# A change to a kernel

A Trainium2 kernel in raw Bass. Each change is traced through the code before it is run; then its result is given, and at the end why.

## The inputs

From the reference program:

~~~python
kernel_name = 'mk_cond_seq_d1_seqx_r2_b22e02'
~~~

The reference program's inputs, by name, type and shape:

~~~text
x: float32 [2, 2048, 576]
cond_1152: float32 [2, 576]
L0_cond_W_qkv: float32 [576, 1728]
L0_cond_b_qkv: float32 [1728]
L0_cond_W_proj: float32 [576, 576]
L0_cond_b_proj: float32 [576]
L0_cond_W_fc1: float32 [576, 2304]
L0_cond_b_fc1: float32 [2304]
L0_cond_W_fc2: float32 [2304, 576]
L0_cond_b_fc2: float32 [576]
L0_cond_W_ada: float32 [576, 3456]
L0_cond_b_ada: float32 [3456]
~~~

## The kernel

This version passes the check below. Parts that the changes do not touch are left out, as marked.

~~~python
from contextlib import ExitStack
import numpy as np
import concourse.bass as bass
from concourse import mybir
F = mybir.dt.float32
R = mybir.dt.float32r
ALU = mybir.AluOpType
ACT = mybir.ActivationFunctionType
AX = mybir.AxisListType
B = 2
L = 2048
C = 576
H = 16
D = 36
# ... lines 15 to 17 left out
SCALE = float(D) ** -0.5
CH = 512
# ... lines 20 to 23 left out
HALF = C // 2
VW = D + 1
NH = B * H
# ... lines 27 to 29 left out
class Scope:
# ... lines 31 to 34 left out
    def ps(self, name, shape):
        return self.ctx.enter_context(self.nc.psum_tensor(f"{self.tag}_{name}", shape, F))
# ... lines 37 to 42 left out
    for kt in range(4):
# ... lines 44 to 47 left out
    for kt in range(4):
        out += [(hh[:, kt, ts], wh[:, kt, ws]), (hh[:, kt, ts], wl[:, kt, ws]), (lo[:, kt, ts], wh[:, kt, ws])]
    return out + [(hh[:, 4, ts], wm[:, ws]), (hh[:, 4, ts], wr[:, ws])]
class GatedWeights:
# ... lines 52 to 73 left out
    def gate(self, e, kt, stg, gt):
        w = stg[kt % 2]
        e.wait_ge(self.ld[kt % 2], (16, 16, 32, 32, 64)[kt])
        e.tensor_tensor(w[:, :], w[:, :], gt[:, self.b, :], ALU.mult).then_inc(self.g, 1)
# ... lines 78 to 87 left out
class Prefetch:
    def __init__(self, S, stg, gt, w, ah, al):
# ... lines 90 to 93 left out
        self.rr = S.sb("rr", [80, HCH, CH], R)
        self.sel = S.sb("sel", [80, KT, 128], R)
        self.gb = S.sb("gb", [128, 2, C])
        self.oi = S.sb("oi", [128, KT, CH])
# ... lines 98 to 101 left out
        self.s_who, self.s_sel, self.s_bc, self.s_gb = S.sem("who"), S.sem("sel"), S.sem("bc"), S.sem("gb")
        self.s_a, self.s_x, self.s_xg = S.sems("a", 2), S.sems("x", 2), S.sem("xg")
        self.s_ta, self.s_u, self.s_ah, self.s_al = S.sem("ta"), S.sem("u"), S.sem("ah"), S.sem("al")
        self.s_rz = S.sem("rz")
        self.s_si, self.s_rc, self.s_rh, self.s_rl, self.s_rr = (S.sem("si"), S.sem("rc"), S.sem("rh"), S.sem("rl"),
                                                                 S.sem("rr"))
# ... lines 108 to 120 left out
    def load_tokens(self, e, c, oi, ot):
        cols = slice(c * CH, (c + 1) * CH)
        e.dma_start(oi[:, 0:4, :], ot[0:512, cols].rearrange("(k p) t -> p k t", p=128)).then_inc(self.s_a[c % 2], 16)
        for r in (0, 64):
            e.dma_start(oi[r:r + 64, 4, :], ot[512:C, cols]).then_inc(self.s_a[c % 2], 16)
# ... lines 126 to 128 left out
    def place(self, e, b, c):
        e.wait_ge(self.s_rl, b + 1)
        rows = slice(c * H, (c + 1) * H)
        e.dma_start(self.rr[0:H, c, :].bitcast(F), self.rh[rows, :].bitcast(F)).then_inc(self.s_rr, 16)
        e.dma_start(self.rr[64:64 + H, c, :].bitcast(F), self.rl[rows, :].bitcast(F)).then_inc(self.s_rr, 16)
class LastTile:
    def __init__(self, src, bias, tf, th, tl, mm, s_mm, s_tf, s_tl, s_qo):
        self.src, self.bias, self.tf, self.th, self.tl = src, bias, tf, th, tl
        self.mm, self.s_mm, self.s_tf, self.s_tl, self.s_qo = mm, s_mm, s_tf, s_tl, s_qo
    def evict(self, e):
        e.wait_ge(self.s_mm, self.mm)
        e.wait_ge(self.s_qo, 32 * (NCH * 5 - 1))
        e.activation(self.tf, self.src, ACT.Identity, bias=self.bias)
        e.activation(self.th[:, :], self.src, ACT.Identity, bias=self.bias).then_inc(self.s_tf, 1)
# ... lines 143 to 153 left out
class LastBlock:
# ... lines 155 to 172 left out
    def store(self, e, ot, sm):
        e.wait_ge(self.s_oc, self.n)
        e.dma_start(ot[C - D:C, T - 512:T], self.oc[0:D, :]).then_inc(self.s_o, 16)
        e.dma_start(sm[H - 1:H, T - 512:T], self.oc[D:D + 1, :]).then_inc(self.s_o, 16)
class Ahead:
    def __init__(self, S, hh, hl, b1, new, kf):
        self.hh, self.hl, self.b1 = hh, hl, b1
        self.oi = S.sb("oi", [128, KT, CH])
# ... lines 181 to 183 left out
        G = FF // 6
# ... lines 185 to 189 left out
        g, kt = divmod(j, KT)
# ... lines 191 to 197 left out
        g, kt = divmod(j, KT)
# ... lines 199 to 229 left out
def program(nc, x, cond, W_qkv, b_qkv, W_proj, b_proj, W_fc1, b_fc1, W_fc2, b_fc2, W_ada, b_ada, out):
    xf = x.rearrange("b l c -> (b l) c")
    of = out.rearrange("b l c -> (b l) c")
    def dram(name, shape):
        return nc.dram_tensor(name, shape, F, kind="Internal").ap()
# ... lines 235 to 245 left out
    with ExitStack() as top:
        P = Scope(nc, top, "g", top)
        ident = P.sb("ident", [128, 128])
# ... lines 249 to 252 left out
        with ExitStack() as late:
            with ExitStack() as both:
                Q = Scope(nc, both, "q", top)
# ... lines 256 to 259 left out
                mx = Q.sb("mx", [128, 16, 4])
                hh0 = Q.sb("hh0", [128, KT, CH], R)
                lo0 = Q.sb("lo0", [128, 4, CH], R)
                nm = Q.sb("nm", [128, 16])
                mh = Q.sb("mh", [16, 128], R)
# ... lines 265 to 281 left out
                with ExitStack() as last:
# ... lines 283 to 286 left out
                    N = Ahead(Scope(nc, late, "n", top, "right"), [hh0, ah0], [lo0, al0],
# ... lines 288 to 294 left out
def phase_qkv(nc, A, ident, adaT, eps, bq, sc, qs0, ks0, qs1, ks1, hh0, lo0, mx, nm, mh, ml, gd, xf, cond, W_ada,
# ... lines 296 to 315 left out
    row = A.sb("row", [2, 640])
    sp = [A.ps(f"sp{i}", [128, 512]) for i in range(2)]
    xn = A.sb("xn", [128, 4, 640])
    st = A.sb("st", [128, 4, 2, 6])
# ... lines 320 to 329 left out
    pt = [pt0, A.ps("pt1", [128, 512])]
# ... lines 331 to 334 left out
    s_cond, s_ident, s_cz = A.sem("cond"), A.sem("ident"), A.sem("cz")
    s_ct, s_sc, s_am0, s_row0 = A.sem("ct"), A.sem("sc"), A.sem("am0"), A.sem("row0")
    s_vhi, s_vlo, s_qhi, s_qlo = A.sem("vhi"), A.sem("vlo"), A.sem("qhi"), A.sem("qlo")
    s_q0, s_q1, s_s, s_mx = A.sem("q0"), A.sem("q1"), A.sem("s"), A.sem("mx")
    s_nm, s_mt, s_mh, s_m = A.sem("nm"), A.sem("mt"), A.sem("mh"), A.sem("m")
    s_bv, s_bn, s_st, s_sd, s_rs, s_xn = (A.sem("bv"), A.sem("bn"), A.sem("st"), A.sem("sd"), A.sem("rs"),
# ... lines 341 to 357 left out
    def high(e, kt, cols, stg, s_w, s_hi):
        e.wait_ge(s_w[kt], (2 if cols is QK else 1) * (16 if kt < 4 else 32))
# ... lines 360 to 375 left out
    def last(c, kind, n):
# ... lines 377 to 394 left out
    def sync(e):
# ... lines 396 to 446 left out
        def first_loads():
# ... lines 448 to 450 left out
            for dst, src, f0, n, r in rows_of(qs0, ks0, qkh, qkl, 0, C):
                e.dma_start(dst[r:r + n, :].bitcast(F), src[f0:f0 + n, 0:L]).then_inc(s_q0, 16)
        def second_loads():
# ... lines 454 to 456 left out
            for dst, src, f0, n, r in rows_of(qs1, ks1, qkh, qkl, D, C + D):
                e.dma_start(dst[r:r + n, :].bitcast(F), src[f0:f0 + n, 0:L]).then_inc(s_q1, 16)
        def max_rows():
            e.wait_ge(s_mh, 1)
            e.dma_start(qs0[108:109, :].bitcast(F), mh[:, :].bitcast(F)).then_inc(s_m, 16)
            e.wait_ge(s_mh, 2)
# ... lines 463 to 509 left out
    def tensor(e):
# ... lines 511 to 540 left out
        def score_max(n):
            h, k = divmod(n, 64)
            qb, k4, q, kk = k // 4, k % 4, (qs0, qs1)[h], (ks0, ks1)[h]
            if n < 2:
                e.wait_ge(s_row, 12)
                e.wait_ge(s_q0, 128)
            else:
                e.wait_ge(s_mx, n - 1)
            if n == 64:
                e.wait_ge(s_mh, 2)
                e.wait_ge(s_q1, 144)
            e.matmul(sp[n % 2][:, :], q[0:108, qb * 128:qb * 128 + 128], kk[0:108, k4 * 512:k4 * 512 + 512],
                     start=True, stop=True).then_inc(s_s, 1)
        def max_rows():
            e.wait_ge(s_nm, 1)
            e.transpose(sp[0][0:16, 0:128], nm[:, :], ident[:, :]).then_inc(s_mt, 1)
# ... lines 557 to 568 left out
        def first_products():
            pairs = [passes_t(wh, wl, wm, wr, hh[0], lo[0], slice(2 * C + u % 2 * HALF, 2 * C + (u % 2 + 1) * HALF),
                              slice(u // 2 * 128, u // 2 * 128 + 128)) for u in range(4)]
            for kt in range(KT):
# ... lines 573 to 579 left out
                for u in range(4):
                    for k in (3 * kt, 3 * kt + 1):
                        w, a = pairs[u][k]
# ... lines 583 to 587 left out
                if kt < 4:
                    e.wait_ge(s_lo, kt + 1)
                    for u in range(4):
                        w, a = pairs[u][3 * kt + 2]
                        e.matmul(pm[u][:, 0:HALF], w, a, start=False, stop=False)
        def idle(n):
            for _ in range(n):
                e.transpose(sp[1][:, 0:128], ident[:, :], ident[:, :])
# ... lines 596 to 606 left out
        def turn_modulation():
            e.wait_ge(s_row0, 7)
            for kt in range(KT):
                ins = e.transpose(sp[0][:, kt * 66:kt * 66 + 66], row0[:, kt * 128:kt * 128 + 128], ident[0:66, 0:66])
# ... lines 611 to 614 left out
        for kt in range(KT):
            ins = e.transpose(cT[:, kt, :], row[:, kt * 128:kt * 128 + 128], ident[0:2, 0:2])
# ... lines 617 to 624 left out
        for c in range(NCH):
            h, l = hh[c % 2], lo[c % 2]
            for k, (kind, n) in enumerate(steps(c)):
                if kind == "qk":
                    vi, p = mod_step(c, n)
                    if vi is not None:
                        modulation(vi, p)
                for m in maxima(c, kind, n):
                    score_max(m)
# ... lines 634 to 639 left out
                elif kind == "qk":
                    product(c, 8 + n, passes(wh, wl, wm, wr, h, l, slice(n * 128, n * 128 + 128), slice(0, CH)),
                            pm[(c * UN + 8 + n) % 4][:, :])
                else:
                    for n2 in range(2):
                        u = 2 * n + n2
                        product(c, u, passes_t(wh, wl, wm, wr, h, l, slice(2 * C + n2 * HALF, 2 * C + (n2 + 1) * HALF),
                                               slice(n * 128, n * 128 + 128)), pm[(c * UN + u) % 4][:, 0:HALF])
# ... lines 648 to 650 left out
    def vector(e):
        def prepare(c, n):
            i = c % 2
            if n < 2:
# ... lines 655 to 657 left out
                for t in range(2 * n, 2 * n + 2):
                    for g in range(2):
                        e.bn_stats(st[:, t, g, :], xin[i][:, t, g * HALF:(g + 1) * HALF]).then_inc(s_bn, 1)
            if n == 1:
                for t in range(4):
                    e.wait_ge(s_bn, 8 * c + 2 * t + 2)
                    e.bn_aggr(mv[:, t, :], st[:, t, :, :]).then_inc(s_st, 1)
                e.wait_ge(s_sd, c + 1)
                e.reciprocal(rs[:, :], sd[:, :]).then_inc(s_rs, 1)
            elif n in (2, 3):
                e.wait_ge(s_rs, c + 1)
                for t in range(2 * n - 4, 2 * n - 2):
                    for a, z, d in ((0, C, 0), (512, C, C)):
                        ins = e.tensor_scalar(xn[:, t, d:d + z - a], xin[i][:, t, a:z], mv[:, t, 0:1], rs[:, t:t + 1],
                                              ALU.subtract, ALU.mult)
# ... lines 673 to 690 left out
        def modulation(vi, p):
            v = VS[vi]
            if p == 3:
# ... lines 694 to 699 left out
                for j in range(2):
                    e.tensor_tensor(row[:, j * HALF:(j + 1) * HALF], sp[j][64 * j:64 * j + 2, 0:HALF],
# ... lines 702 to 704 left out
            elif p == 9 and v in (3, 4):
                e.wait_ge(s_tr, vi)
                e.tensor_scalar(adaT[:, v, :, :].rearrange("p k b -> p (k b)"), sp[0][:, 0:10],
                                1.0 if v == 4 else 0.0, None, ALU.add).then_inc(s_ad, 1)
        def first_modulation():
# ... lines 710 to 715 left out
            turned = sp[0][:, 0:66 * KT].rearrange("p (k r) -> p k r", r=66)
            for v in range(2):
                e.tensor_scalar(adaT[:, v, :, :], turned[:, :, 64 * v:64 * v + 2], 1.0 if v else 0.0, None,
# ... lines 719 to 728 left out
        e.tensor_tensor(sc[:, :, :], cT[:, :, :], rc[:, :, :], ALU.mult).then_inc(s_sc, 1)
# ... lines 730 to 734 left out
        for kt in range(KT):
            low(e, kt, V, sv, s_vhi, s_vlo)
            prepare(0, 5 + kt)
        for c in range(NCH):
            for k, (kind, n) in enumerate(steps(c)):
                if kind == "qk":
                    vi, p = mod_step(c, n)
                    if vi is not None:
                        modulation(vi, p)
                for m in maxima(c, kind, n):
                    e.wait_ge(s_s, m + 1)
# ... lines 746 to 748 left out
                    e.tensor_reduce(mx[:, k4, m % 4:m % 4 + 1], sp[m % 2][:, :], AX.X, ALU.max).then_inc(s_mx, 1)
                if (c, kind, n) == (NCH - 1, "v", 2):
                    e.wait_ge(s_mx, 64)
                    e.tensor_reduce(nm[:, :], mx[:, :, :], AX.X, ALU.max, negate=True).then_inc(s_nm, 1)
                elif (c, kind, n) == (NCH - 1, "qk", 0):
                    e.wait_ge(s_mt, 1)
                    e.tensor_copy(mh[:, :], sp[0][0:16, 0:128]).then_inc(s_mh, 1)
                    e.wait_ge(s_mh, 1)
                    e.tensor_tensor(ml[:, :], sp[0][0:16, 0:128], mh[:, :].bitcast(F), ALU.subtract).then_inc(s_mh, 1)
                if kind == "qk" and not last(c, kind, n):
# ... lines 759 to 761 left out
                elif kind == "v":
                    for n2 in range(2):
# ... lines 764 to 770 left out
                        e.tensor_tensor(vx[c % 2][:, n2 * H // 2:(n2 + 1) * H // 2, n, 0:D],
                                        pm[(c * UN + u) % 4][:, 0:HALF].rearrange("p (h d) -> p h d", d=D),
                                        bv[:, n2 * HALF:(n2 + 1) * HALF].rearrange("p (h d) -> p h d", d=D),
# ... lines 774 to 780 left out
    def scalar(e):
        def prepare(c, n):
            if n == 1:
                e.wait_ge(s_st, 4 * (c + 1))
                e.wait_ge(s_cz, 2)
                e.activation(sd[:, :], mv[:, :, 1], ACT.Sqrt, bias=eps[:, 0:1]).then_inc(s_sd, 1)
            elif 5 <= n < 10:
# ... lines 788 to 795 left out
                if k < 3:
                    e.activation(hh[0][:, kt, :], pt[j][:, :], ACT.Identity, bias=adaT[:, 0, kt, b:b + 1],
                                 scale=adaT[:, 1, kt, b:b + 1]).then_inc(s_hh, 1)
                e.activation(hf[j][:, :], pt[j][:, :], ACT.Identity, bias=adaT[:, 0, kt, b:b + 1],
                             scale=adaT[:, 1, kt, b:b + 1]).then_inc(s_hf, 1)
        e.wait_ge(s_ct, 1)
        e.activation(ex[:, :, :], cT[:, :, :], ACT.Exp, scale=-1.0).then_inc(s_sc, 1)
# ... lines 803 to 811 left out
        for kt in range(KT):
# ... lines 813 to 815 left out
        for c in range(NCH):
            for k, (kind, n) in enumerate(steps(c)):
# ... lines 818 to 820 left out
                elif (c, kind, n) == (NCH - 1, "v", 0):
                    e.activation(ex[:, 0, :], sc[:, 0, :], ACT.Exp)
                if kind == "qk" and not last(c, kind, n):
# ... lines 824 to 833 left out
    def gpsimd(e):
        def ones(i):
            e.memset(vx[i][:, :, :, D:D + 1].rearrange("p h t o -> p (h t) o"), 1.0).then_inc(s_on, 1)
        e.memset(ident[:, :], 0.0).then_inc(s_ident, 1)
        e.wait_ge(s_ident, 1)
        e.affine_select(out=ident[:, :], in_=ident[:, :], compare_op=ALU.not_equal, fill=1.0, base=0,
# ... lines 840 to 854 left out
        block.scalar(scalar)
        block.gpsimd(gpsimd)
    return LastTile(pm[(NCH * UN - 1) % 4][:, :], bq[:, NF - 1:NF], tf[0], th[0], tl[0], NCH * UN, s_mm, s_tf, s_tl, s_qo[0])
def phase_attention(nc, A, W, tile, ident, qs0, ks0, qs1, ks1, mx, nm, mh, ml, gd, W_proj, b_proj, xf, qkh, qkl, vd,
                    ot, sm):
    NB = 3
    NP = 6
    G = NH * 32
    NHB = G // 2
    NBLK = G // 8
    W0 = 24
    LAST = NHB // 2 - 8
    INV = NBLK // 2 + 6
    THERE = 40
    oa = [A.sb(f"oa{i}", [VW, 512]) for i in range(2)]
    ob = [A.sb(f"ob{i}", [VW, 512]) for i in range(2)]
    qs = [qs0, qs1, A.sb("qs2", [128, L], R)]
    ks = [ks0, ks1, A.sb("ks2", [128, L], R)]
    km = [A.sb(f"km{i}", [128, L // 2], R) for i in range(2)]
# ... lines 874 to 931 stand in the diff
    def rows_there(e, h):
        if h:
            e.wait_ge(s_m[h % NB], 32 * (h // NB + (h % NB > 0)))
    def weight(b):
        j, r = divmod(b - W0, 4) if b is not None else (-1, 0)
        return divmod(j, KT) if 0 <= j < 2 * KT and r == 0 else (None, None)
    def before(s, n):
        return None if s.b is None else s.b - n
    def sync(e):
        def load(h):
            i, b, hd = h % NB, h // H, h % H
            sl = slice(b * L, (b + 1) * L)
            if h >= NB:
                e.wait_ge(s_st, 64 * (h - 2))
            if h == H:
                tile.stored(e)
# ... lines 948 to 954 stand in the diff
            e.dma_start(km[h % 2][64:64 + D, :].bitcast(F),
                        qkh[C + hd * D:C + hd * D + D, b * L + L // 2:(b + 1) * L]).then_inc(sem, 16)
        def load_v(h):
            if h > 1:
                e.wait_ge(s_pv, 32 * (h - 1))
            e.dma_start(vs[h % 2][:, :, :].rearrange("p k d -> p (k d)"), vd[h, :, :]).then_inc(s_v[h % 2], 16)
        def max_rows(h):
            i = h % NB
            e.wait_ge(s_mh, 2 * h - 1)
            e.dma_start(qs[i][108:109, :].bitcast(F), mh[:, :].bitcast(F)).then_inc(s_m[i], 16)
            e.wait_ge(s_mh, 2 * h)
            e.dma_start(qs[i][109:110, :].bitcast(F), ml[:, :].bitcast(F)).then_inc(s_m[i], 16)
        load_km(1, s_one)
        load_v(0)
        e.dma_start(ks[2][108:110, :].bitcast(F), ks0[108:110, :].bitcast(F)).then_inc(s_one, 16)
        for b in range(2):
            e.dma_start(W.gt[:, b, :], gd[0, b, :].partition_broadcast(128)).then_inc(W.s_bc, 16)
            e.dma_start(W.gb[:, b, :], b_proj.partition_broadcast(128)).then_inc(W.s_bc, 16)
        tile.store(e, qkh, qkl)
        e.wait_ge(W.s_rz, 1)
        for s in plan:
            i, kt = weight(s.b)
            if i is not None:
# ... lines 978 to 980 left out
            if s.late is not None:
                max_rows(s.late)
            if s.hb < NHB:
                h, r = divmod(s.hb, 16)
                if r == 0 and h + 2 < NH:
                    load(h + 2)
                if r == 4 and h + 1 < NH:
                    load_v(h + 1)
            if s.block is not None:
                h, u = divmod(s.block, 4)
                hd, i = h % H, s.block % 2
                cols = slice((h // H) * L + u * 512, (h // H) * L + u * 512 + 512)
                e.wait_ge(s_oc, s.block + 1)
                e.dma_start(ot[hd * D:hd * D + D, cols], oc[i][0:D, :]).then_inc(s_o[i], 16)
                e.dma_start(sm[hd:hd + 1, cols], oc[i][D:D + 1, :]).then_inc(s_o[i], 16)
# ... lines 996 to 999 left out
                elif s.block == INV + 4:
                    for c in range(HCH):
                        W.place(e, 0, c)
            if s.b == LAST - 2:
                W.load_tokens(e, 0, W.oi, ot)
            elif s.b == LAST + 1:
                e.wait_ge(W.s_sel, 5)
                W.load_x(e, 0, W.x1, xf)
        for i in range(NB):
            e.wait_ge(s_qk[i], 144 * len(range(i, NH, NB)) - (144 if i < 2 else 0))
            e.wait_ge(s_m[i], 32 * len(range(i, NH, NB)) - (32 if i == 0 else 0))
        e.wait_ge(s_one, 32)
        for i in range(2):
            e.wait_ge(s_v[i], 16 * NH // 2)
        e.wait_ge(W.s_a[0], 48)
        e.wait_ge(W.s_x[0], 16)
        e.wait_ge(W.s_bc, 64)
        e.wait_ge(W.s_si, 64)
        e.wait_ge(W.s_rr, 32 * HCH)
# ... lines 1019 to 1050 stand in the diff
                e.wait_ge(s_v[h % 2], 16 * (h // 2 + 1))
            if g == 0:
                e.wait_ge(tile.s_tf, NCH * NF)
            elif j == 0:
                e.wait_ge(s_oa, 2 * blk)
            e.wait_ge(s_p, 2 * g + 2)
            for a in range(2):
# ... lines 1058 to 1100 stand in the diff
        def select():
            e.memset(W.sel[:, :, :].bitcast(F), 0.0).then_inc(W.s_sel, 1)
            e.wait_ge(W.s_sel, 1)
            e.wait_ge(W.s_who, 3)
            cols, who = W.sel[:, :, :].rearrange("h k c -> h (k c)"), W.x1[0:H, 0, :]
            for r in (0, 64):
                e.tensor_copy(cols[r:r + H, 0:C], who).then_inc(W.s_sel, 1)
                e.tensor_copy(cols[r:r + H, C:640], who[:, 512:C]).then_inc(W.s_sel, 1)
        for s in plan:
            if s.block is not None:
                i = s.block % 2
                e.wait_ge(s_pv, 8 * (s.block + 1))
                if s.block > 1:
                    e.wait_ge(s_oc, s.block - 1)
# ... lines 1115 to 1124 stand in the diff
                W.invert(e, 0)
            if s.b == LAST:
                select()
# ... lines 1128 to 1142 stand in the diff
                e.wait_ge(s_pv, 8 * (s.block + 1))
# ... lines 1144 to 1154 stand in the diff
            if i is not None:
                W.w[i].high(e, kt, W.stg)
            if s.turn is not None:
                e.wait_ge(W.s_u, s.turn + 1)
                e.activation(W.ah[:, s.turn, :], W.oi[:, s.turn, :], ACT.Copy).then_inc(W.s_ah, 1)
    def gpsimd(e):
        def low(kt):
            e.wait_ge(W.s_ah, kt + 1)
            if kt == 0:
                e.wait_ge(s_st, 64 * (NH - 1))
            if kt < 4:
                e.tensor_tensor(W.al[:, kt, :], W.oi[:, kt, :], W.ah[:, kt, :].bitcast(F), ALU.subtract).then_inc(
                    W.s_al, 1)
            else:
                e.wait_ge(W.s_al, kt)
                e.wait_ge(W.s_xg, 4)
                e.tensor_tensor(W.ah[64:128, kt, :], W.oi[64:128, kt, :], W.ah[64:128, kt, :].bitcast(F),
                                ALU.subtract).then_inc(W.s_al, 1)
                e.wait_ge(W.s_al, KT)
# ... lines 1174 to 1176 left out
        e.memset(W.rr[:, :, :].bitcast(F), 0.0).then_inc(W.s_rz, 1)
# ... lines 1178 to 1183 left out
        e.affine_select(out=who, in_=who, compare_op=ALU.is_ge, fill=0.0, base=0, pattern=[[1, C]],
                        channel_multiplier=-D).then_inc(W.s_who, 1)
        e.wait_ge(W.s_who, 2)
        e.affine_select(out=who, in_=who, compare_op=ALU.is_ge, fill=0.0, base=D - 1, pattern=[[-1, C]],
                        channel_multiplier=D).then_inc(W.s_who, 1)
        e.wait_ge(W.s_bc, 64)
        for b in range(2):
            e.tensor_tensor(W.gb[:, b, :], W.gb[:, b, :], W.gt[:, b, :], ALU.mult).then_inc(W.s_gb, 1)
        e.wait_ge(W.s_gb, 2)
        for s in plan:
            if s.block is not None:
# ... lines 1195 to 1202 left out
            if i is not None:
                W.w[i].gate(e, kt, W.stg, W.gt)
            i, kt = weight(before(s, 2))
            if i is not None:
                W.w[i].low(e, kt, W.stg)
            if s.b is not None and LAST + 2 <= s.b < LAST + 2 + KT:
# ... lines 1209 to 1219 left out
def phase_proj(nc, A, W, rest, first, N, ident, ks0, adaT, eps, gd, xf, ot, sm, W_fc1, b_fc1, hth, htl, hw,
               y1):
    gb, sel = W.gb, W.sel
    oi = [W.oi, N.oi]
# ... lines 1224 to 1228 left out
    st = [A.sb(f"st{i}", [128, 4, 2, 6]) for i in range(2)]
# ... lines 1230 to 1235 left out
    pt = [A.ps(f"pt{i}", [128, 512]) for i in range(4)]
    pm = N.pf
    s_a, s_x, s_xg, s_ta, s_u, s_ah, s_al = W.s_a, W.s_x, W.s_xg, W.s_ta, W.s_u, W.s_ah, W.s_al
    s_y, s_mm, s_x1, s_nb = A.sems("y", 2), A.sem("mm"), A.sem("xa"), A.sem("nb")
    s_bn, s_st, s_sd, s_rs, s_xn = A.sem("bn"), A.sem("st"), A.sem("sd"), A.sem("rs"), A.sem("xn")
# ... lines 1241 to 1243 left out
    def turn(c):
        return [("turn", c, kt) for kt in range(KT)]
# ... lines 1246 to 1258 left out
    def beside(c):
        places = [[] for _ in range(8)]
# ... lines 1261 to 1263 left out
        places[2].append(("load_x", c + 1, 0))
        for n in range(8):
            if c + 1 < NCH and n < 5:
                places[n] += turn(c + 1)[n:n + 1]
# ... lines 1268 to 1290 left out
    slots = [(kind, c * KT + kt) for kind, c, kt in work() if kind in ("turn", "back")]
    place = {k: n for n, k in enumerate(slots)}
    def turned_free(e, kind, k):
        n = place[kind, k] - 4
        if n >= 0:
            was, j = slots[n]
            if was == "turn":
                e.wait_ge(s_u, j + 1)
# ... lines 1299 to 1304 left out
    def ring(c, n):
# ... lines 1306 to 1314 left out
    def sync(e):
        def load(c):
            if c > 1:
                e.wait_ge(s_u, KT * (c - 1))
            W.load_tokens(e, c, oi[c % 2], ot)
# ... lines 1320 to 1326 left out
        for i in range(2):
            e.wait_ge(W.s_o[i], 32 * 2 * NH)
        W.load_sums(e, 1, sm)
        for kind, c, n in work():
            rows = slice(c * CH, (c + 1) * CH)
# ... lines 1332 to 1339 left out
            elif kind == "project" and (c, n) == (HCH - 3, 5):
                e.wait_ge(s_ta, KT * (HCH - 1))
                for n in range(HCH - 1):
                    W.place(e, 1, n)
            elif kind == "project" and (c, n) == (HCH - 2, 5):
                e.wait_ge(W.s_rr, 32 * (2 * HCH - 1))
                e.wait_ge(s_ta, KT * HCH)
                W.place(e, 1, HCH - 1)
            elif kind == "project" and piece(c, n) is not None:
                first.load(e, piece(c, n), W.stg, W_fc1)
            elif kind == "project" and c == SPARE and n < 6:
                e.wait_ge(s_u, KT * NCH)
# ... lines 1352 to 1360 left out
            elif kind == "store":
# ... lines 1362 to 1367 left out
                elif c < SPARE:
                    for kt in (range(3), range(3, KT))[n]:
                        r = 128 if kt < 4 else 64
                        e.wait_ge(s_hf, c * KT + kt + 1)
                        e.dma_start(hw[kt, 0:r, rows], hr[0:r, ring(c, kt), :]).then_inc(s_ho[c % 2], 16)
# ... lines 1373 to 1382 left out
    def tensor(e):
        for kind, c, n in work():
            i, k = c % 2, c * KT + n
            if kind == "turn":
# ... lines 1387 to 1389 left out
                e.matmul(pt[place[kind, k] % 4][:, :], sel[:, n, :], W.rr[:, c % HCH, :], start=True, stop=True).then_inc(
                    s_ta, 1)
            elif kind == "back":
                e.wait_ge(s_xn, 4 * (c + 1))
                turned_free(e, kind, k)
                for t in range(4):
                    ins = e.transpose(pt[place[kind, k] % 4][:, t * 128:t * 128 + 128],
                                      xn[:, t, n * 128:n * 128 + 128], ident[:, :])
                ins.then_inc(s_tb, 1)
            elif kind == "fc1":
# ... lines 1400 to 1405 left out
                if n == 3:
                    pairs = passes(N.wh, N.wl, N.wm, N.wr, N.hh[0], N.hl[0], slice(0, 128), slice(0, CH))
                else:
                    pairs = passes(first.wh, first.wl, first.wm, first.wr, N.hh[0], N.hl[0],
                                   slice(n * 128, n * 128 + 128), slice(0, CH))
                for p, (w, a) in enumerate(pairs):
# ... lines 1412 to 1416 left out
            elif kind == "project":
# ... lines 1418 to 1427 left out
                pairs = passes_t(w.wh, w.wl, w.wm, w.wr, ah[i], al[i], slice(n2 * HALF, (n2 + 1) * HALF),
                                 slice(t * 128, t * 128 + 128))
                for p, (w, a) in enumerate(pairs):
                    ins = e.matmul(pm[m % 4][:, 0:HALF], w, a, start=p == 0, stop=p == 13)
                ins.then_inc(s_mm, 1)
    def vector(e):
        def low_h(c, n):
            oh, ol = N.hh[c % 2], N.hl[c % 2]
            h = pt[place["back", c * KT + n] % 4]
# ... lines 1437 to 1445 left out
        for kind, c, n in work():
            i, k = c % 2, c * KT + n
            if kind == "turn":
                u = pt[place[kind, k] % 4]
                e.wait_ge(s_ta, k + 1)
# ... lines 1451 to 1454 left out
                e.tensor_tensor(af[k % 3][:, :], u[:, :], oi[i][:, n, :], ALU.mult).then_inc(s_u, 1)
            elif kind == "project":
                m, t, cs = 8 * c + n, n // 2, slice(n % 2 * HALF, n % 2 * HALF + HALF)
# ... lines 1458 to 1460 left out
                if c == 0 and n > 4:
                    for q in ((0, 1), (2,), (3,))[n - 5]:
                        W.invert(e, 1, slice(q * 128, q * 128 + 128))
                elif m == 9:
                    W.low(e, 1)
            elif kind == "stats":
                e.wait_ge(s_x1, 8 * c + 2 * n + 2)
                for g in range(2):
                    e.bn_stats(st[i][:, n, g, :], x1[c % 2][:, n, g * HALF:(g + 1) * HALF]).then_inc(s_bn, 1)
                e.wait_ge(s_bn, 8 * c + 2 * n + 2)
                e.bn_aggr(mv[i][:, n, :], st[i][:, n, :, :]).then_inc(s_st, 1)
            elif kind == "rs":
# ... lines 1473 to 1477 left out
                e.scalar_tensor_tensor(nb[i][:, :], mv[i][:, :, 0], -1.0, rs[i][:, :], ALU.mult, ALU.mult).then_inc(s_nb, 1)
# ... lines 1479 to 1497 left out
    def scalar(e):
        def high(c, n):
# ... lines 1500 to 1503 left out
            e.activation(N.hh[c % 2][:, n, :], pt[place["back", k] % 4][:, :], ACT.Copy).then_inc(s_hh, 1)
        rest.evict_odd(e)
        for kind, c, n in work():
# ... lines 1507 to 1516 left out
            elif kind == "turn":
                e.wait_ge(s_u, k + 1)
# ... lines 1519 to 1521 left out
            elif kind == "rs":
                e.wait_ge(s_st, 4 * (c + 1))
# ... lines 1524 to 1532 left out
            elif kind == "back" and c not in (0, SPARE):
                e.wait_ge(s_tb, k + 1)
                ring_free(e, c, n)
                e.activation(hr[:, ring(c, n), :], pt[place[kind, k] % 4][:, :], ACT.Identity,
                             bias=adaT[:, 3, n, b:b + 1], scale=adaT[:, 4, n, b:b + 1]).then_inc(s_hf, 1)
            elif kind == "back":
# ... lines 1539 to 1542 left out
                e.activation(h[:, :], h[:, :], ACT.Identity, bias=adaT[:, 3, n, b:b + 1],
                             scale=adaT[:, 4, n, b:b + 1]).then_inc(s_hf, 1)
# ... lines 1545 to 1548 left out
        for kind, c, n in work():
# ... lines 1550 to 1588 left out
def phase_mlp(nc, A, first, N, gd, hth, htl, hw, y1, y2, of, W_fc1, b_fc1, W_fc2, b_fc2):
# ... lines 1590 to 1643 left out
    def bank(n, f):
        ring = pf + pm if n == 0 else pf[0:1] + pm + pf[1:4]
        return ring[f % 8]
# ... lines 1647 to 1664 left out
    def sync(e):
        def load_w(k):
            src, r0, rows, c0, cols, _, _ = piece(k)
# ... lines 1668 to 1670 left out
            last = (6, 7, 9, 10)[j] if j < 4 else k - 4
            e.wait_ge(s_wlo, last + 1 - DONE)
            for r in range(0, 128, rows):
                e.dma_start(stg[j % 4][r:r + rows, 0:cols], src[r0:r0 + rows, c0:c0 + cols]).then_inc(s_w[j % 4], 16)
# ... lines 1675 to 1703 left out
        for n in range(NN):
# ... lines 1705 to 1710 left out
            src, dst = (y1, y2) if n < NCH else (y2, of)
            for t in range(4):
# ... lines 1713 to 1715 left out
                e.dma_start(yi[y % 2][:, :], src[r0:r0 + 128, :]).then_inc(s_yi[y % 2], 16)
# ... lines 1717 to 1737 left out
    def tensor(e):
        def bank_free(n, f):
            if f >= 8:
                e.wait_ge(s_af, NT * n + f - 8 + 1)
            elif n and 1 <= f < 5:
                e.wait_ge(s_ug, 8 * (n - 1) + 4 + f)
            elif n:
                e.wait_ge(s_af, NT * n)
        def last_products(n):
# ... lines 1747 to 1749 left out
            for f in range(GROUP):
# ... lines 1751 to 1754 left out
                else:
                    e.matmul(bank(n, f)[:, :], w[64:128, c0:c0 + 128], hx[i], start=False, stop=True).then_inc(s_f1, 1)
        for n in range(NN):
# ... lines 1758 to 1762 left out
            for f in range(4 if n == 0 else 0, NT):
# ... lines 1764 to 1768 left out
                if f < 3:
                    pairs = passes(first.wh, first.wl, first.wm, first.wr, hh[i], hl[i],
                                   slice(f * 128, f * 128 + 128), slice(0, CH))
                else:
                    pairs = passes(wh, wl, wm, wr, hh[i], hl[i], slice((f - 3) * 128, (f - 3) * 128 + 128),
# ... lines 1774 to 1800 left out
    def vector(e):
# ... lines 1802 to 1816 left out
        for n in range(NN):
# ... lines 1818 to 1833 left out
            for t in range(4):
                y = 4 * n + t
                for n2 in range(2):
# ... lines 1837 to 1841 left out
                    e.tensor_tensor(ug[m % 2][:, :], pm[m % 4][:, 0:HALF], gt[:, b, cs], ALU.mult).then_inc(s_ug, 1)
# ... lines 1843 to 1884 left out
    def gpsimd(e):
        e.wait_ge(s_c, 64)
        e.wait_ge(s_al, NT)
        for b in range(2):
            e.tensor_tensor(gb[:, b, :], gb[:, b, :], gt[:, b, :], ALU.mult).then_inc(s_gb, 1)
# ... lines 1890 to 1901 left out
def kernel(**inputs):
# ... lines 1903 to 1906 left out
    for name in _INS:
        a = np.ascontiguousarray(inputs[name])
        arrays[f"in_{name}"] = a
        args.append(nc.dram_tensor(f"in_{name}", a.shape, mybir.dt.from_np(a.dtype), kind="ExternalInput").ap())
    args.append(nc.dram_tensor("out_0", (B, L, C), F, kind="ExternalOutput").ap())
# ... lines 1912 to 1914 left out
~~~

## The check

Each version is built for the chip and then run in the instruction-level simulator with its race detector on. The run must end, and the outputs must be finite and agree with the reference within bounds. A version can fail by a data race, a semaphore race, a deadlock, NaN or inf, wrong values, a read of memory that it has not written, or a refusal by the build. The simulator fills memory that was never written with NaN and refuses most reads of bytes that still belong to an earlier tile.

## Change 1, to the kernel above

~~~diff
--- before.py
+++ after.py
@@ -874,58 +874,55 @@
     vs = [A.sb(f"vs{i}", [128, 16, VW]) for i in range(2)]
     pt = [A.sb(f"pt{i}", [128, 1024]) for i in range(NP)]
     oc = W.oc
-    st = [A.ps(f"st{i}", [128, 512]) for i in range(3)]
+    ring = [A.ps(f"st{i}", [128, 512]) for i in range(3)]
     op = A.ps("op", [128, 512])
-    sp2 = [A.ps(f"sp{i}", [128, 1024]) for i in range(2)]
-    sp = [sp2[i // 2][:, i % 2 * 512:i % 2 * 512 + 512] for i in range(4)]
+    ring += [A.ps(f"st{i}", [128, 512]) for i in range(3, 7)]
     s_qk, s_m, s_v, s_o = A.sems("qk", NB), A.sems("m", NB), A.sems("v", 2), W.s_o
     s_one = A.sem("one")
     s_s, s_mx, s_nm, s_mt, s_mh = A.sem("s"), A.sem("mx"), A.sem("nm"), A.sem("mt"), A.sem("mh")
     s_st, s_p, s_pv, s_oa, s_oc = A.sem("st"), A.sem("p"), A.sem("pv"), A.sem("oa"), A.sem("oc")
     class Step:
         pass
-    plan, slots = [], []
+    plan, uses = [], []
+    def use(kind, n):
+        uses.append((kind, n))
+        return len(uses) - 1
     todo = THERE
     for hb in range(NHB + 1):
         s = Step()
         s.hb, s.last = hb, None
         s.b = hb // 2 if hb % 2 == 0 else None
         s.late = plan[-1].last if plan else None
-        s.units = []
-        for _ in range(min(2 if hb else 0, 32 * NH - todo)):
-            s.units.append((todo, len(slots)))
-            slots.append(("mx", todo))
-            todo += 1
-            if todo % 32 == 0:
-                s.last = todo // 32 - 1
-        s.slot = None
-        if s.late is not None:
-            s.slot = len(slots)
-            slots.append(("mh", s.late))
-            X0 = 4 * (hb + 1)
+        s.pairs, s.units = [], []
+        for q in range(2):
+            if hb < NHB:
+                x = 4 * hb + 2 * q
+                s.pairs.append((x, use("st", x), use("st", x + 1)))
+            if hb and todo < 32 * NH:
+                m = 2 * (todo - THERE)
+                s.units.append((todo, use("mx", m), use("mx", m + 1)))
+                todo += 1
+                if todo % 32 == 0:
+                    s.last = todo // 32 - 1
+        s.slot = None if s.late is None else use("mh", s.late)
         s.turn = s.b - LAST - 1 if s.b is not None and LAST < s.b <= LAST + KT else None
+        s.turned = None if s.turn is None else use("turn", s.turn)
         s.now = hb - 1 if hb else None
         s.block = (hb - 5) // 4 if hb > 4 and hb % 4 == 1 else None
         plan.append(s)
-    def slot_free(e, k):
-        if k > 1:
-            kind, n = slots[k - 2]
-            if kind == "mx":
-                e.wait_ge(s_mx, n - THERE + 1)
+    def bank(k):
+        return ring[k % 7]
+    def bank_free(e, k):
+        if k > 6:
+            kind, n = uses[k - 7]
+            if kind == "st":
+                e.wait_ge(s_p, n + 1)
+            elif kind == "mx":
+                e.wait_ge(s_mx, n + 1)
+            elif kind == "mh":
+                e.wait_ge(s_mh, 2 * n)
             else:
-                e.wait_ge(s_mh, 2 * n)
-    spare = 2 * ((len(slots) - 1) % 2)
-    six = [st[(X0 + j) % 3][:, :] for j in range(3)] + [sp[j] for j in range(4) if j != spare]
-    def bank(x):
-        return st[x % 3][:, :] if x < X0 else six[(x - X0) % 6]
-    def bank_free(e, x):
-        if x < X0 + 3:
-            if x > 2:
-                e.wait_ge(s_p, x - 2)
-        elif x < X0 + 6:
-            e.wait_ge(s_mx, 32 * NH - THERE)
-        else:
-            e.wait_ge(s_p, x - 5)
+                e.wait_ge(W.s_u, n + 1)
     def loaded(e, h):
         if h > 1:
             e.wait_ge(s_qk[h % NB], 144 * (h // NB + (h % NB > 1)))
@@ -948,7 +945,7 @@
             for dst, src, f0, n, r in rows_of(qs[i], ks[i], qkh, qkl, hd * D, C + hd * D):
                 e.dma_start(dst[r:r + n, :].bitcast(F), src[f0:f0 + n, sl]).then_inc(s_qk[i], 16)
             if h > 2:
-                e.wait_ge(s_s, 32 * (h - 1) - THERE)
+                e.wait_ge(s_s, 2 * (32 * (h - 1) - THERE))
             load_km(h, s_qk[i])
         def load_km(h, sem):
             b, hd = divmod(h, H)
@@ -1019,32 +1016,38 @@
         for w in W.w:
             w.loaded(e)
     def tensor(e):
-        def score_max(n, slot):
+        def score_max(n, ka, kb):
             h, k = divmod(n, 32)
             qb, c, i = k // 2, k % 2, h % NB
             queries, keys = slice(qb * 128, qb * 128 + 128), slice(c * 512, c * 512 + 512)
             loaded(e, h)
             if n == THERE:
                 e.wait_ge(s_one, 32)
-            slot_free(e, slot)
-            e.matmul(sp[slot % 2 * 2], qs[i][0:D, queries], ks[i][0:D, keys], start=True, stop=True)
-            e.matmul(sp[slot % 2 * 2 + 1], qs[i][64:64 + D, queries], km[h % 2][64:64 + D, keys], start=True,
+            bank_free(e, ka)
+            e.matmul(bank(ka)[:, :], qs[i][0:D, queries], ks[i][0:D, keys], start=True, stop=True).then_inc(s_s, 1)
+            bank_free(e, kb)
+            e.matmul(bank(kb)[:, :], qs[i][64:64 + D, queries], km[h % 2][64:64 + D, keys], start=True,
                      stop=True).then_inc(s_s, 1)
         def max_rows(h, slot):
             e.wait_ge(s_nm, h)
-            slot_free(e, slot)
-            e.transpose(sp[slot % 2 * 2][0:16, 0:128], nm[:, :], ident[:, :]).then_inc(s_mt, 1)
-        def scores_t(x):
-            h, u, kb = x // 64, (x // 16) % 4, x % 16
+            bank_free(e, slot)
+            e.transpose(bank(slot)[0:16, 0:128], nm[:, :], ident[:, :]).then_inc(s_mt, 1)
+        def scores_t(x, ka, kb):
+            h, u, kb0 = x // 64, (x // 16) % 4, x % 16
             i = h % NB
             if x % 64 == 0:
                 if h == 2:
                     e.wait_ge(s_one, 32)
                 loaded(e, h)
                 rows_there(e, h)
-            bank_free(e, x)
-            e.matmul(bank(x), ks[i][0:110, kb * 128:kb * 128 + 128], qs[i][0:110, u * 512:u * 512 + 512],
-                     start=True, stop=True).then_inc(s_st, 1)
+            qrows = slice(u * 512, u * 512 + 512)
+            ka_rows, kb_rows = slice(kb0 * 128, kb0 * 128 + 128), slice(kb0 * 128 + 128, kb0 * 128 + 256)
+            bank_free(e, ka)
+            e.matmul(bank(ka)[:, :], ks[i][0:64, ka_rows], qs[i][0:64, qrows], start=True, stop=False)
+            bank_free(e, kb)
+            e.matmul(bank(kb)[:, :], ks[i][64:110, kb_rows], qs[i][64:110, qrows], start=True, stop=False)
+            e.matmul(bank(ka)[:, :], ks[i][64:110, ka_rows], qs[i][64:110, qrows], start=False, stop=True).then_inc(s_st, 1)
+            e.matmul(bank(kb)[:, :], ks[i][0:64, kb_rows], qs[i][0:64, qrows], start=False, stop=True).then_inc(s_st, 1)
         def products(g):
             h, blk, j = g // 32, g // 8, g % 8
             if g % 32 == 0:
@@ -1058,43 +1061,42 @@
                 ins = e.matmul(op[64 * a:64 * a + VW, :], vs[h % 2][:, 2 * j + a, :],
                                pt[g % NP][:, a * 512:a * 512 + 512], start=j == 0, stop=j == 7)
             ins.then_inc(s_pv, 1)
-        def turn(kt):
+        def turn(kt, slot):
             e.wait_ge(W.s_sel, 5)
             e.wait_ge(W.s_rr, 32 * HCH)
-            e.wait_ge(s_mh, 2 * (NH - 1))
-            if kt:
-                e.wait_ge(W.s_u, kt)
-            e.matmul(sp[spare], W.sel[:, kt, :], W.rr[:, 0, :], start=True, stop=True).then_inc(W.s_ta, 1)
+            bank_free(e, slot)
+            e.matmul(bank(slot)[:, :], W.sel[:, kt, :], W.rr[:, 0, :], start=True, stop=True).then_inc(W.s_ta, 1)
         for s in plan:
-            for n, slot in s.units:
-                score_max(n, slot)
-            if s.hb < NHB:
-                for q in range(4):
-                    scores_t(4 * s.hb + q)
+            for q in range(2):
+                for p in s.pairs[q:q + 1]:
+                    scores_t(*p)
+                for u in s.units[q:q + 1]:
+                    score_max(*u)
             if s.late is not None:
                 max_rows(s.late, s.slot)
             if s.turn is not None:
-                turn(s.turn)
+                turn(s.turn, s.turned)
             if s.now is not None:
                 for q in range(2):
                     products(2 * s.now + q)
     def vector(e):
-        def score_max(n, slot):
+        def score_max(n, *slots):
             k = n % 32
-            e.wait_ge(s_s, n - THERE + 1)
             if k < 2:
                 e.wait_ge(s_nm, n // 32 - 1)
-            e.tensor_reduce(mx[:, k // 2, k % 2 * 2:k % 2 * 2 + 2],
-                            sp2[slot % 2][:, :].rearrange("p (a t) -> p a t", a=2), AX.X, ALU.max).then_inc(s_mx, 1)
+            for a in range(2):
+                col = k % 2 * 2 + a
+                e.wait_ge(s_s, 2 * (n - THERE) + a + 1)
+                e.tensor_reduce(mx[:, k // 2, col:col + 1], bank(slots[a])[:, :], AX.X, ALU.max).then_inc(s_mx, 1)
         def row_max(h):
-            e.wait_ge(s_mx, 32 * (h + 1) - THERE)
+            e.wait_ge(s_mx, 2 * (32 * (h + 1) - THERE))
             if h > 1:
                 e.wait_ge(s_mt, h - 1)
             e.tensor_reduce(nm[:, :], mx[:, :, :], AX.X, ALU.max, negate=True).then_inc(s_nm, 1)
         def max_rows(h, slot):
             e.wait_ge(s_mt, h)
             rows_there(e, h - 1)
-            src = sp[slot % 2 * 2][0:16, 0:128]
+            src = bank(slot)[0:16, 0:128]
             e.tensor_copy(mh[:, :], src).then_inc(s_mh, 1)
             e.wait_ge(s_mh, 2 * h - 1)
             e.tensor_tensor(ml[:, :], src, mh[:, :].bitcast(F), ALU.subtract).then_inc(s_mh, 1)
@@ -1115,10 +1117,10 @@
                 e.tensor_copy(ob[i][:, :], op[0:VW, :]).then_inc(s_oa, 1)
             if s.hb == 0:
                 tile.low(e)
-            for n, slot in s.units:
-                score_max(n, slot)
-                if n % 32 == 31:
-                    row_max(n // 32)
+            for u in s.units:
+                score_max(*u)
+                if u[0] % 32 == 31:
+                    row_max(u[0] // 32)
             if s.late is not None:
                 max_rows(s.late, s.slot)
             if s.block == INV:
@@ -1128,15 +1130,15 @@
             if s.turn is not None:
                 e.wait_ge(W.s_ta, s.turn + 1)
                 e.wait_ge(W.s_a[0], 48)
-                e.tensor_tensor(W.oi[:, s.turn, :], sp[spare], W.oi[:, s.turn, :], ALU.mult).then_inc(
+                e.tensor_tensor(W.oi[:, s.turn, :], bank(s.turned)[:, :], W.oi[:, s.turn, :], ALU.mult).then_inc(
                     W.s_u, 1)
     def scalar(e):
-        def exps(x):
+        def exps(x, k):
             g, a = divmod(x, 2)
             e.wait_ge(s_st, x + 1)
             if g >= NP and a == 0:
                 e.wait_ge(s_pv, g - NP + 1)
-            e.activation(pt[g % NP][:, a * 512:a * 512 + 512], bank(x), ACT.Exp, scale=SCALE).then_inc(s_p, 1)
+            e.activation(pt[g % NP][:, a * 512:a * 512 + 512], bank(k)[:, :], ACT.Exp, scale=SCALE).then_inc(s_p, 1)
         for s in plan:
             if s.block is not None:
                 i = s.block % 2
@@ -1144,11 +1146,11 @@
                 if s.block > 1:
                     e.wait_ge(s_oc, s.block - 1)
                 e.activation(oa[i][:, :], op[64:64 + VW, :], ACT.Copy).then_inc(s_oa, 1)
-            if s.hb < NHB:
-                if s.hb == 0:
-                    tile.evict(e)
-                for q in range(4):
-                    exps(4 * s.hb + q)
+            if s.hb == 0:
+                tile.evict(e)
+            for x, ka, kb in s.pairs:
+                exps(x, ka)
+                exps(x + 1, kb)
             if s.block == INV + 1:
                 W.high(e, 0)
             i, kt = weight(before(s, 2))
~~~

### Trace

1. The diff, hunk by hunk.
- PSUM: `st0..2`, `op`, then `st3..6` replace three `st`, `op` and two 1024-wide `sp`.
- Plan: one list `uses` numbers every bank use, `bank(k)` is `ring[k % 7]`, and `bank_free` waits on the reader of use k-7 through `s_p`, `s_mx`, `s_mh` or `W.s_u`.
- `sync.load`: the `s_s` threshold doubles.
- `tensor`: `score_max` increments `s_s` twice. `scores_t` handles two key blocks with four matmuls, on rows 0:64 and 64:110. `turn` loses its `s_mh` and `s_u` waits.
- `vector`: two reductions per unit, `s_mx` doubled, new banks for `max_rows` and turn.
- `scalar`: `exps` takes a use index, and `tile.evict` moves out of the `NHB` test.

2. PSUM space and bank positions. Seven ring tensors plus `op` take 8 banks of 2 KiB, which is the whole 16 KiB. Previously it was 3 + 1 + 4 banks, also 8. `op` remains the fourth tensor allocated. This matters because `tile.src`, a bank of the earlier phase, is still read by `evict`, and only `products(0)` guards with `e.wait_ge(tile.s_tf, NCH * NF)` before writing. The old code wrote the first three banks and the last four without that wait, and still passed. `op` keeps the guarded place, so no ring bank newly falls on the tile.

3. Does the issue order on TensorE equal the order of `uses`? Step hb=0 records st0, st1, st2, st3 as uses 0..3. Step 1 records st4, st5, mx0, mx1, st6, st7, mx2, mx3 as 4..11. The tensor loop runs `s.pairs[q:q+1]` then `s.units[q:q+1]`, then `max_rows`, then `turn`, which is the same order. There are 1024-40=984 units, two per step, ending at hb=492, so no step holds one unit only. At hb=512 `pairs` is empty and so is the slice.

4. `bank_free` values. Use 7 (mx1) is on bank 0 and waits for use 0, `("st", 0)`: `s_p >= 1`, given by `exps(0)`. Use 13 lies on bank 6, last held by use 6, `("mx", 0)`: `s_mx >= 1`, the first reduction of unit 40. Reduction index 2*(n-40)+a gives count 2*(n-40)+a+1, which matches `n + 1` with the doubled n. An `mh` use of head h waits `s_mh >= 2h`; `max_rows` increments twice per head from h=1, and the second increment sits on the last reader of the bank. A turn use waits `W.s_u >= kt + 1`, on the instruction that reads it. Each threshold therefore covers the last reader.

5. Deadlock through the ring? In a middle step the eighth use waits on the step's first, an `st` whose `exps` needs `s_st` and, once g >= NP, an `s_pv` count that products of earlier steps give. Scalar reaches those exps after its copy of `op`, which needs `s_pv >= 8*(block+1)`. For block 0 at hb=5 those are products g=0..7, issued by hb=4. Vector's `ob` copy needs the same count. `products(8)` at hb=5 waits `s_oa >= 2`, which both copies supply before the rest of their step. No wait looks forward.

6. Max rows. Head h completes when todo=32(h+1), at hb=16h-4, so `late` is at 16h-3. The transpose waits `s_nm >= h`, from `row_max` in the step before. `scores_t` needs the rows at hb=16h, three steps later. `max_rows` on vector needs `rows_there(h-1)`, whose DMAs sync issued a head earlier. For h=31: last unit at 492, late at 493. Closed.

7. `load(h)` waits `s_s >= 2*(32*(h-1)-40)`. For h=3 that is 48, the two matmuls of units 40..63, the last readers of `km[1]` for head 1. Sync asks for it at hb=16, while units of head 1 end at hb=12. No stall, and the half count is correct. The `s_st >= 64*(h-2)` wait still means whole heads, since each x increments once, on the last matmul that writes its bank.

8. `scores_t` values. x is even, so kb0 is 0,2,..,14 and the second slice ends at 2048. Bank ka gets rows 0:64 (`start=True`) plus 64:110 (`start=False`); kb gets 64:110 first, then 0:64. Each sum covers the 110 rows once. The clear by kb's `start=True` covers only its own bank, so ka's open sum survives. K of 64 at partition 0 and 46 at partition 64 are legal starts. `exps(x, ka)` waits x+1 and the next waits x+2, in increment order.

9. Do row tiles collide in a bank? The Trainium skill's PSUM page warns that two TensorE writes from different row tiles of one mode into a bank at the same time raise a collision, and that software must keep them apart. Here bank ka is written by tile 0 then tile 64, with no semaphore between. The sequence is ka/T0, kb/T64, ka/T64, kb/T0. The third needs tile 64, occupied by the second. The TensorE page states that matmuls start and end in program order, so the first has ended no later than the second. All stream 512 columns. The fourth likewise starts after the third, which follows the second on its own tile. Thus each bank's two writers are separated by an intermediate matmul on the later one's tile or by program order. The drain tail is not bounded exactly, and a detector that demands a semaphore between row tiles would object. This is the one place not fully closed.

10. Vector `score_max`. Columns k%2*2+a are 0..3 and each reduction waits `s_s >= 2*(n-40)+a+1`. `row_max(1)` waits 48 increments, which is units 40..63; the columns of units 32..39 come from the phase before, as `THERE` sets. Overwriting `mx` for the next head waits `s_nm` at k<2, and the queue order covers later k.

11. `turn`. It runs at b=249..253, hb=498..506, after all units and the mh of head 31. The old `s_mh` and `s_u` waits protected one spare bank; now `bank_free` waits on the specific earlier reader. The product writes `W.oi` in place after `s_ta` and `s_a[0] >= 48`, unchanged. `W.ah` still follows `W.s_u`, which follows `s_ta`, issued behind all head 30 scores.

12. `evict` at hb=0 runs before the pairs as before. The left-out return lines hand the last block on; `op` keeps its name and place.

13. Weighing. Ring, counts, heads and phase edges all agree. The riskiest new access is the second write into bank ka from row tile 64, closed by the in-order matmuls and the intervening `bank(kb)` matmul on the same tile. A bank conflict report there is the main alternative. The forecast is a pass.

Verdict before the run: it passes the check (chance of passing: 66 in 100).

### Result

The version failed with a data race.

~~~text
PsumBankConflict: PSUM bank conflict (core 0): PE WRITE(b_st0) and the earlier PE WRITE(b_st0) both use PSUM bank 0, partitions 0-31, and nothing orders them: the earlier instruction is PE instruction #2262 and engine PE is only synchronized with PE instructions through #2261. PSUM collision: two Tensor Engine matmuls from different row tiles (stationary operands at SBUF partitions 0 and 64, tiling mode 64x128) write the same PSUM bank quadrant (partitions 0-127 and 0-127) without ordering. The PE array runs different row tiles of one tiling mode concurrently; on trn2 this is NRT error 1004 (PSUM_COLLISION) at 4 or more fp32 columns per matmul and silently wrong sums at 1-2 columns.
Prior Instruction I-5632 :  PE Matmult out=[dt.float32@b_st0_set:[[512, 128], [1, 512]]] in=[dt.float32r@q_qs0_set:[[2048, 64], [1, 512]], dt.float32r@q_ks0_set:[[2048, 64], [1, 128]]] start_tensor_calc=True stop_tensor_calc=False tile_size=(64, 128) tile_position=(0, 0) 
Current Instruction I-5634 :  PE Matmult out=[dt.float32@b_st0_set:[[512, 128], [1, 512]]] in=[dt.float32r@q_qs0_set+131072:[[2048, 46], [1, 512]], dt.float32r@q_ks0_set+131072:[[2048, 46], [1, 128]]] start_tensor_calc=False stop_tensor_calc=True tile_size=(64, 128) tile_position=(64, 0)  update:S[b_s_st]++1
~~~

## Trying a fix

Step 9 names this fault: I-5632 is the `start=True` matmul into `bank(ka)` at tile (0, 0), I-5634 the `stop=True` one at (64, 0), both on `b_st0`, bank 0. The `bank(kb)` matmul between them orders nothing. Each bank's second write needs a semaphore wait on its first; `bank(kb)` repeats the slip.

~~~diff
--- before.py
+++ after.py
@@ -880,5 +880,5 @@
     s_qk, s_m, s_v, s_o = A.sems("qk", NB), A.sems("m", NB), A.sems("v", 2), W.s_o
     s_one = A.sem("one")
-    s_s, s_mx, s_nm, s_mt, s_mh = A.sem("s"), A.sem("mx"), A.sem("nm"), A.sem("mt"), A.sem("mh")
+    s_s, s_mx, s_half, s_mt, s_mh = A.sem("s"), A.sem("mx"), A.sem("half"), A.sem("mt"), A.sem("mh")
     s_st, s_p, s_pv, s_oa, s_oc = A.sem("st"), A.sem("p"), A.sem("pv"), A.sem("oa"), A.sem("oc")
     class Step:
@@ -919,5 +919,5 @@
                 e.wait_ge(s_p, n + 1)
             elif kind == "mx":
-                e.wait_ge(s_mx, n + 1)
+                e.wait_ge(s_mx, n + (n // 2 + THERE) // 32)
             elif kind == "mh":
                 e.wait_ge(s_mh, 2 * n)
@@ -1030,5 +1030,5 @@
                      stop=True).then_inc(s_s, 1)
         def max_rows(h, slot):
-            e.wait_ge(s_nm, h)
+            e.wait_ge(s_mx, 2 * (32 * (h + 1) - THERE) + h)
             bank_free(e, slot)
             e.transpose(bank(slot)[0:16, 0:128], nm[:, :], ident[:, :]).then_inc(s_mt, 1)
@@ -1044,7 +1044,8 @@
             ka_rows, kb_rows = slice(kb0 * 128, kb0 * 128 + 128), slice(kb0 * 128 + 128, kb0 * 128 + 256)
             bank_free(e, ka)
-            e.matmul(bank(ka)[:, :], ks[i][0:64, ka_rows], qs[i][0:64, qrows], start=True, stop=False)
+            e.matmul(bank(ka)[:, :], ks[i][0:64, ka_rows], qs[i][0:64, qrows], start=True, stop=False).then_inc(s_half, 1)
             bank_free(e, kb)
-            e.matmul(bank(kb)[:, :], ks[i][64:110, kb_rows], qs[i][64:110, qrows], start=True, stop=False)
+            e.matmul(bank(kb)[:, :], ks[i][64:110, kb_rows], qs[i][64:110, qrows], start=True, stop=False).then_inc(s_half, 1)
+            e.wait_ge(s_half, x + 2)
             e.matmul(bank(ka)[:, :], ks[i][64:110, ka_rows], qs[i][64:110, qrows], start=False, stop=True).then_inc(s_st, 1)
             e.matmul(bank(kb)[:, :], ks[i][0:64, kb_rows], qs[i][0:64, qrows], start=False, stop=True).then_inc(s_st, 1)
@@ -1084,5 +1085,6 @@
             k = n % 32
             if k < 2:
-                e.wait_ge(s_nm, n // 32 - 1)
+                h = n // 32
+                e.wait_ge(s_mx, 2 * (32 * h - THERE) + h - 1)
             for a in range(2):
                 col = k % 2 * 2 + a
@@ -1090,8 +1092,8 @@
                 e.tensor_reduce(mx[:, k // 2, col:col + 1], bank(slots[a])[:, :], AX.X, ALU.max).then_inc(s_mx, 1)
         def row_max(h):
-            e.wait_ge(s_mx, 2 * (32 * (h + 1) - THERE))
+            e.wait_ge(s_mx, 2 * (32 * (h + 1) - THERE) + h - 1)
             if h > 1:
                 e.wait_ge(s_mt, h - 1)
-            e.tensor_reduce(nm[:, :], mx[:, :, :], AX.X, ALU.max, negate=True).then_inc(s_nm, 1)
+            e.tensor_reduce(nm[:, :], mx[:, :, :], AX.X, ALU.max, negate=True).then_inc(s_mx, 1)
         def max_rows(h, slot):
             e.wait_ge(s_mt, h)
~~~

Waiting for `x + 2` on `s_half` counts both opening matmuls, so both closing writes are ordered. To keep the number of semaphores unchanged, `s_nm` is folded into `s_mx`: heads finish in Vector order, so each completed head adds one to every later threshold, and the last count is 1999. The risks are a left-out use of `s_nm` or `s_mx` and a second fault at `ring[3:7]`; both look less likely than a pass. Chance of passing: 77 in 100.

The patched version passed the check.

The run confirms that waiting for both opening matmuls cures the fault and that row tiling survives; it was not run on a chip. The third matmul needs only the first opening, and the fourth needs the second; the one wait for `x + 2` serves both, so it also holds the third for the second. Folding `s_nm` into `s_mx` was not tested alone. The forecast's worries about `ring[3:7]` and left-out uses were guesses, and neither showed.

## Why change 1 failed

The rule that decides the case is in the message and on the Trainium skill's PSUM page: different row tiles may not access one bank at the same time, and software must synchronize them. Before the change one matmul over rows `0:110` wrote each block of scores in `scores_t`, so no such block had a second write from another row tile.

The message and that page put error 1004 on overlapping writes of this kind. Whether the intervening 512-column matmul keeps the writes apart on a chip was not run, so harm there is possible but unsettled.

The trace in hindsight. Step 9 reached the right pair and the right rule, then argued it away: "each bank's two writers are separated by an intermediate matmul on the later one's tile or by program order". It let the in-order start and completion of matmuls stand in for synchronization. The PSUM page asks software for that synchronization, and the TensorE page has row tiles running concurrently, about 4 ns apart at the start.

Neither of the two opening matmuls had a `then_inc`, so no wait before the third could count the first. That absence was readable before the run.

Step 9 even said that a detector wanting a semaphore "would object" and called the place "not fully closed". Step 13 then called the same access "closed by the in-order matmuls", which contradicts it.

The deciding counts of steps 3, 4 and 7 hold: uses 0 to 11, 984 units ending at hb=492, and the threshold 48.

To carry over. When two matmuls from different row tiles of one tiling mode, such as those at partitions 0 and 64, write the same partitions of one PSUM bank, whether or not they belong to one accumulation, check for a wait or an explicit drain that orders the two writes; queue order and a matmul to another bank in between do not count.
